# A change to a kernel

A Trainium2 kernel in raw Bass. Each change is traced through the code before it is run; then its result is given, and at the end why.

## The inputs

From the reference program:

~~~python
kernel_name = 'mk_pixart_resid_d2_seqx_r2_9dcc82'
~~~

The reference program's inputs, by name, type and shape:

~~~text
x: float32 [4, 2048, 512]
ctx_1024: float32 [4, 154, 512]
condB_tau: float32 [4]
fside_BxS2_0: float32 [4, 154]
L0_xcond_Wq: float32 [512, 512]
L0_xcond_bq: float32 [512]
L0_xcond_Wk: float32 [512, 512]
L0_xcond_bk: float32 [512]
L0_xcond_Wv: float32 [512, 512]
L0_xcond_bv: float32 [512]
L0_xcond_Wo: float32 [512, 512]
L0_xcond_bo: float32 [512]
L0_ffn_gate_weight: float32 [32, 512]
L0_ffn_gate_up_proj: float32 [32, 768, 512]
L0_ffn_down_proj: float32 [32, 512, 384]
L1_xcond_Wq: float32 [512, 512]
L1_xcond_bq: float32 [512]
L1_xcond_Wk: float32 [512, 512]
L1_xcond_bk: float32 [512]
L1_xcond_Wv: float32 [512, 512]
L1_xcond_bv: float32 [512]
L1_xcond_Wo: float32 [512, 512]
L1_xcond_bo: float32 [512]
L1_ffn_routing_token: float32 [512]
L1_ffn_light_gamma: float32 [512]
L1_ffn_light_w1: float32 [512, 256]
L1_ffn_light_b1: float32 [256]
L1_ffn_light_w2: float32 [256, 512]
L1_ffn_light_b2: float32 [512]
L1_ffn_heavy_gamma: float32 [512]
L1_ffn_heavy_w1: float32 [512, 2048]
L1_ffn_heavy_b1: float32 [2048]
L1_ffn_heavy_w2: float32 [2048, 512]
L1_ffn_heavy_b2: float32 [512]
~~~

## The kernel

This version passes the check below. Parts that the changes do not touch are left out, as marked.

~~~python
from contextlib import ExitStack
import math
import concourse.bass as bass
from concourse import mybir
F32 = mybir.dt.float32
F32R = mybir.dt.float32r
BF16 = mybir.dt.bfloat16
I32 = mybir.dt.int32
ALU = mybir.AluOpType
ACT = mybir.ActivationFunctionType
AX = mybir.AxisListType.X
P = 128
B, SEQ, D = 4, 2048, 512
NTOK = B * SEQ
KEYS = 154
KTAIL = KEYS - P
# ... lines 17 to 23 stand in the diff
NG = NTOK // GTOK
NT = NTOK // P
E, F, CAP, TOPK = 32, 384, 512, 8
# ... lines 27 to 31 left out
LIGHT, HEAVY = 256, 2048
HC = HEAVY // P
XW = D + E
# ... lines 35 to 40 stand in the diff
    def __init__(self, nc, ctx, tag, names):
        self.by = {n: nc.alloc_semaphore(f"{tag}_{n}") for n in names.split()}
        def give_back():
# ... lines 44 to 60 left out
def constants(nc, ctx, c):
    c["ident"] = ctx.enter_context(nc.sbuf_tensor("ident", [P, P], F32))
    c["ps"] = ctx.enter_context(nc.psum_tensor("ps", [P, 8, 512], F32))
    with ExitStack() as own:
# ... lines 65 to 67 left out
        def _(pool):
            pool.memset(c["ident"][:], 0.0).then_inc(s["zero"], 1)
            pool.wait_ge(s["zero"], 1)
            pool.affine_select(out=c["ident"][:], in_=c["ident"][:], compare_op=ALU.not_equal, fill=1.0,
                               base=0, pattern=[[-1, P]], channel_multiplier=1)
def reached(engine, sem, value):
    if not (isinstance(value, int) and value <= 0):
        engine.wait_ge(sem, value)
def context_view(c):
    return c["pr"][:].rearrange("p k h n -> p (k h n)").rearrange("p (k b n) -> p k b n", k=DC, b=B)
def kv_tables(nc, ctx, tag, c=None):
    def sb(name, shape, dt=F32):
        return ctx.enter_context(nc.sbuf_tensor(f"{tag}_{name}", shape, dt))
# ... lines 81 to 88 left out
    k["vm"], k["vt"] = sb("vm", [P, B, D]), sb("vt", [B * KTAIL, D])
# ... lines 90 to 99 left out
def key_rows(scr, l):
    return scr[f"kst{l}"].rearrange("b r (h g n) -> r b h g n", h=HG, n=KEYS)
def store_keys(sp, scr, l, k, half, s):
    two = slice(2 * half, 2 * half + 2)
    for h in range(HG):
        r = slice(DK * h, DK * (h + 1))
        for at, rows_of in ((0, k["high"]), (DK, k["high"]), (2 * DK, k["low"])):
            sp.dma_start(key_rows(scr, l)[at:at + DK, two, h], rows_of[r, two].bitcast(F32)).then_inc(s["stored"], 16)
def store_values(sp, scr, l, k, half, s):
# ... lines 109 to 118 stand in the diff
    pe.wait_ge(ctx_in, 16)
    for j in range(KV_JOBS):
# ... lines 121 to 125 left out
        if j == KV_JOBS - 1:
            pe.wait_ge(s["tail"], 1)
        for i in range(DC):
            if j < 8:
                n, half = j % 4, j // 4
# ... lines 131 to 135 left out
            else:
                mm = pe.matmul(ps[0:B * KTAIL, bank, :], k["tailT"][:, i, :], k["wv"][:, i, :],
                               start=(i == 0), stop=(i == DC - 1))
        mm.then_inc(s["matmul"], 1)
def key_value_phase(nc, a, scr, c):
    with ExitStack() as ctx:
        def sb(name, shape, dt=F32):
            return ctx.enter_context(nc.sbuf_tensor(f"kv_{name}", shape, dt))
# ... lines 144 to 150 stand in the diff
        block = ctx.enter_context(nc.Block())
        @block.sync
        def _(sp):
# ... lines 154 to 157 left out
                sp.dma_start(c["x_turn"][:, t, :], rows(a["x"], 0)[:, t, :]).then_inc(c["x_first"][t], 16)
            sp.dma_start(c["x_sum"][:], a["WqT0"].rearrange("(k p) n -> p k n", p=P)).then_inc(c["wq_first"], 16)
# ... lines 160 to 166 stand in the diff
            sp.wait_ge(s["dlow"], 1)
            for l in range(2):
                for r, rows_of in ((3 * DK, dhigh), (3 * DK + 1, dlow)):
                    sp.dma_start(scr[f"kst{l}"][:, r, :].rearrange("b (h n) -> h b n", n=KEYS),
                                 rows_of[0:HEADS].bitcast(F32)).then_inc(s["cleared"], 16)
            for half in range(2):
                sp.wait_ge(s["evacuated"], 8 + 2 * half + 2)
                store_values(sp, scr, 0, k, half, s)
            sp.wait_ge(s["cleared"], 16 * 6)
            sp.wait_ge(s["evacuated"], KV_JOBS)
            store_tails(sp, scr, 0, k, s)
            sp.wait_ge(s["stored"], KV_STORED)
# ... lines 179 to 183 left out
        def _(act):
            act.wait_ge(s["ctx_in"], 16)
            act.copy(k["tailT"][:].rearrange("p k (b n) -> p k b n", b=B), k["ctxT"][:, :, :, P:KEYS]).then_inc(s["tail"], 1)
        @block.vector
        def _(dve):
            dve.memset(zero[:], 0.0).then_inc(s["zeroed"], 1)
            dve.wait_ge(s["tau_in"], 32)
            dve.tensor_scalar(k["tau"][:], k["tau"][:], 1.0 / math.sqrt(DK), None, ALU.mult).then_inc(s["scaled"], 1)
            dve.wait_ge(s["scaled"], 1)
            for j in range(KV_JOBS):
                bank = j % 8
                if j == 8:
                    dve.wait_ge(s["delta_in"], 16)
                    dve.tensor_scalar(delta[:], delta[:], 1.0 / math.sqrt(DK), None, ALU.mult).then_inc(s["dscaled"], 1)
# ... lines 198 to 203 left out
                if j < 8:
                    n, half = j % 4, j // 4
                    two = slice(2 * half, 2 * half + 2)
                    for b in (2 * half, 2 * half + 1):
                        dve.tensor_scalar(k["kf"][:, j % 2, b % 2, :], ps[:, bank, (b % 2) * KEYS:(b % 2 + 1) * KEYS],
                                          k["bk"][:, n:n + 1], k["tau"][:, b:b + 1], ALU.add, ALU.mult).then_inc(s["kf"], 1)
# ... lines 210 to 214 left out
                elif j < 12:
                    op = dve.tensor_tensor(k["vm"][:, j - 8, :], ps[:, bank, :], k["bv"][:], ALU.add)
                else:
                    op = dve.tensor_tensor(k["vt"][:], ps[0:B * KTAIL, bank, :], k["bv"][0:B * KTAIL, :], ALU.add)
                op.then_inc(s["evacuated"], 1)
def token_phase(nc, l, a, scr, c, x_in, x_rows):
    gate = l == 0
    with ExitStack() as ctx:
        def sb(name, shape, dt=F32):
            return ctx.enter_context(nc.sbuf_tensor(f"t{l}_{name}", shape, dt))
# ... lines 225 to 234 stand in the diff
        qT = sb("qT", [P, 2, D])
# ... lines 236 to 245 stand in the diff
        if gate:
            zT = sb("zT", [P, TG, D])
            wg = sb("wg", [P, DC, E])
            part = sb("part", [P, GTOK])
# ... lines 250 to 253 left out
            ssq, rn, score = sb("ssq", [P, TG]), sb("rn", [P, TG]), sb("score", [P, TG])
        ps = c["ps"]
# ... lines 256 to 267 stand in the diff
        flat = ps[:].rearrange("p b n -> p (b n)")
        STACK = 16 * 3 * HG
# ... lines 270 to 281 stand in the diff
        QH = (25, 1, 10, 15) if gate else (23, 2, 8, 15)
        LOG = 31
        SX = (0, 1, 1, 5) if gate else (0, 1, 3, 4)
        NX = (7, 7, 7, 7) if gate else (6, 7, 8, 11)
        SS = (14, 17, 24, 29) if gate else (13, 21, 28, 31)
        NZ = (0, 0, 1, 1) if gate else (3, 7, 10, 13)
# ... lines 288 to 295 stand in the diff
        PART = 29
        SQ = (8, 13, 14, 22)
# ... lines 298 to 317 left out
                body(n, n % 2, 0 <= n - 2 < NG, 0 <= n - 1 < NG, 0 <= n < NG, n + 1 < NG, n + 2 < NG, (n - 1) // PER, n // PER)
        def x_bank(j, k):
# ... lines 320 to 325 stand in the diff
            return (T_BANK, 0, 1, 2)[k] if last(j) else T_BANK
        def z_of(j):
            return z if gate or j < NG - 1 else c["z_last"]
        def o_slot(par, k):
            return 2 * par + k if k < 2 else 2 + k
        def load_keys(sp, j, g):
            b = j // PER
            reached(sp, s["scored"], UNITS * (j - 1) + TG * (g + 1) if j else 0)
            sp.dma_start(kst[:, g, :].bitcast(F32).rearrange("r (h n) -> r h n", h=HG),
                         key_rows(scr, l)[:, b, :, g, :]).then_inc(s[f"k_in{g}"], 16)
        def load_values(sp, j, g):
# ... lines 337 to 343 stand in the diff
                for t in range(TG):
                    sp.dma_start(x[:, t, :], rows(x_in, 0)[:, t, :]).then_inc(s[f"x_first{t}"], 16)
# ... lines 346 to 348 left out
            for g in range(GROUPS):
                load_keys(sp, 0, g)
            for g in range(GROUPS):
# ... lines 352 to 357 left out
            def stack_up(j, n):
                sp.wait_ge(s["q_high"], DC * j + n + 1)
                for at in (0, 2 * DK) if (j, n) != (0, 0) else (0,):
                    for h in range(HG):
                        sp.dma_start(stack[at:at + DK, HG * (n % 2) + h, :].bitcast(F32),
                                     qhigh[h * DK:(h + 1) * DK, n % 2, :].bitcast(F32)).then_inc(s[f"stacked{n}"], 16)
                sp.wait_ge(s["q_low"], DC * j + n + 1)
                for h in range(HG):
                    sp.dma_start(stack[DK:2 * DK, HG * (n % 2) + h, :].bitcast(F32),
                                 qlow[h * DK:(h + 1) * DK, n % 2, :].bitcast(F32)).then_inc(s[f"stacked{n}"], 16)
# ... lines 368 to 387 left out
            def store_x(j):
                sp.wait_ge(s["resid"], TG * (j + 1))
# ... lines 390 to 393 left out
            def first_layer(i, par, prev2, prev, cur, nxt, nxt2, before, batch):
                if i == NG:
                    sp.wait_ge(s["xnT_mm"], DC * NG)
                    sp.dma_start(x[:], a["WkT1"].rearrange("(k p) n -> p k n", p=P)).then_inc(c["key_weights_in"], 16)
                    sp.wait_ge(s["p_mm"], UNITS * NG)
# ... lines 399 to 427 left out
            def second_layer(i, par, prev2, prev, cur, nxt, nxt2, before, batch):
# ... lines 429 to 452 left out
                if prev:
# ... lines 454 to 460 left out
            sp.wait_ge(s["x_stored"], 16 * NG)
        @block.gpsimd
# ... lines 463 to 472 stand in the diff
                pool.wait_ge(s[kind + "_ve"], n + 1)
                pool.tensor_tensor(rstd[:, which, :], ve[:, which, :], half[:],
# ... lines 475 to 478 left out
            def query_low(j, n):
                pool.wait_ge(s["q_high"], DC * j + n + 1)
                pool.tensor_tensor(qlow[:, n % 2, :], qT[:, n % 2, :], qhigh[:, n % 2, :].bitcast(F32),
                                   ALU.subtract).then_inc(s["q_low"], 1)
# ... lines 483 to 493 stand in the diff
                        if k == AHEAD:
                            rstd_of(0, "x", 0)
# ... lines 496 to 501 left out
                    pool.memset(stack[3 * DK:KROWS, :, :].bitcast(F32), 1.0).then_inc(s["ones"], 1)
# ... lines 503 to 505 left out
                for st in range(UNITS):
# ... lines 507 to 509 left out
                    for at in (2 * st, 2 * st + 1):
# ... lines 511 to 519 left out
                        if at == RN and prev2 and not gate:
                            pool.wait_ge(s["ssq_c"], i - 1)
                            pool.tensor_tensor(rn[:], ssq[:], half[:], ALU.pow).then_inc(s["rn"], 1)
# ... lines 523 to 532 left out
        def _(dve):
            def statistics(which, kind, n, src, tiles):
                for t in tiles:
                    dve.bn_stats(stat[:, which, t, :], src[:, t, :]).then_inc(s[kind + "_stats"], 1)
# ... lines 537 to 540 left out
                for t in range(TG):
                    dve.bn_aggr(mv[:, which, t, :], stat[:, which, t, :]).then_inc(s[kind + "_mv"], 1)
            def normed(which, kind, n, src, dst, done, tiles):
                dve.wait_ge(s[kind + "_rstd"], n + 1)
                for t in tiles:
                    dve.tensor_scalar(dst[:, t, 0:D], src[:, t, :], mv[:, which, t, 0:1],
                                      rstd[:, which, t:t + 1], ALU.subtract, ALU.mult).then_inc(s[done], 1)
            if gate:
                dve.memset(tick[:], 0.0).then_inc(s["logit"], 1)
            def maximum(i, u):
                dve.wait_ge(s["scored"], UNITS * i + u + 1)
                at = BASE[u % 2]
                dve.tensor_reduce(negmax[:, u, :],
                                  flat[:, at:at + HG * APART].rearrange("p (h n) -> p h n", h=HG)[:, :, 0:KEYS],
                                  AX, ALU.max, negate=True).then_inc(s["negmax"], 1)
            def query_high(j, n):
                dve.wait_ge(s["q_out"], DC * j + n + 1)
                if n >= 2:
                    dve.wait_ge(s[f"stacked{n - 2}"], STACK * (j + 1))
                else:
                    reached(dve, s[f"stacked{n + 2}"], STACK * j)
# ... lines 562 to 568 stand in the diff
                if t == 0:
                    reached(dve, s["pv"], GROUPS * i + g - 1)
                dve.tensor_copy(pTm[:, g % 2, :, t * P:(t + 1) * P],
                                ps[:, 4, :].rearrange("p (h n) -> p h n", h=HG)).then_inc(s["pTm"], 1)
            def residual(j, t):
                dve.wait_ge(s["proj"], TG * j + t + 1)
# ... lines 575 to 577 left out
                dve.tensor_tensor(xs[:, t, :], ps[:, o_bank(j, t), :], xbo[:, t, :], ALU.add).then_inc(s["resid"], 1)
            def x_low(j, k):
                dve.wait_ge(s["xnT_high"], DC * j + k + 1)
                dve.tensor_tensor(xnT[1][:, k, :], ps[:, x_bank(j, k), :], xnT[0][:, k, :].bitcast(F32),
                                  ALU.subtract).then_inc(s["xnT_low"], 1)
# ... lines 583 to 589 stand in the diff
                if k == 0:
                    reached(dve, s["part_mm"], j)
                dve.tensor_copy(zT[:, k, :], ps[:, z_bank(j, k), :]).then_inc(s["zT_dve"], 1)
            def logits(j):
                dve.wait_ge(s["side_mm"], j + 1)
                reached(dve, s["side_out"], j)
                dve.tensor_reduce(logit[:], ps[:, T_BANK, :].rearrange("p (t k e) -> p t e k", k=DC, e=E),
# ... lines 597 to 607 left out
            def dot(j, t):
                reached(dve, s["dot"], TG * j + t)
                dve.tensor_tensor_reduce(out=junk[:], in0=z_of(j)[:, t, 0:D], in1=rt[:], scale=1.0,
                                         scalar=0.0, op0=ALU.mult, op1=ALU.add,
                                         accum_out=score[:, t:t + 1]).then_inc(s["dot"], 1)
            def turn(i, par, prev2, prev, cur, nxt, nxt2, before, batch):
# ... lines 614 to 616 left out
                for at in range(2 * UNITS):
# ... lines 618 to 658 left out
                    if at in SS and prev:
                        t = SS.index(at)
                        dve.wait_ge(s["resid"], TG * (i - 1) + t + 1)
# ... lines 662 to 671 left out
                    if prev2 and not gate:
# ... lines 673 to 676 left out
                        if at == SSQ:
                            dve.wait_ge(s["ssq"], TG * (i - 1))
                            dve.tensor_scalar(ssq[:], ssq[:], 1e-24, 1.0 / D, ALU.max, ALU.mult).then_inc(s["ssq_c"], 1)
# ... lines 680 to 685 left out
        def _(act):
            def query_out(j, n):
                act.wait_ge(s["q_mm"], DC * j + n + 1)
                reached(act, s["q_low"], DC * j + n - 1)
                act.activation(qT[:, n % 2, :], ps[:, A_BANK, :], ACT.Identity,
                               bias=bq[:, n:n + 1]).then_inc(s["q_out"], 1)
# ... lines 692 to 702 stand in the diff
                if t == 0:
                    reached(act, s["pv"], GROUPS * i + g - 1)
                act.copy(pTm[:, g % 2, :, t * P:(t + 1) * P],
                         ps[:, 4, :].rearrange("p (h n) -> p h n", h=HG)).then_inc(s["pTm"], 1)
            def x_turned(j, k):
                act.wait_ge(s["xnT_mm"], DC * j + k + 1)
                reached(act, s["q_mm"], DC * j)
                act.copy(xnT[0][:, k, :], ps[:, x_bank(j, k), :]).then_inc(s["xnT_high"], 1)
            def z_turned(j, k):
# ... lines 712 to 714 left out
                act.copy(zT[:, k, :], ps[:, z_bank(j, k), :]).then_inc(s["zT_act"], 1)
            def part_out(j):
                act.wait_ge(s["part_mm"], j + 1)
                reached(act, s["side_mm"], j)
                act.copy(part[:], ps[:, T_BANK, :]).then_inc(s["part"], 1)
            def square(j, t):
# ... lines 721 to 725 left out
                act.activation(junk2[:], z_of(j)[:, t, 0:D], ACT.Square,
                               accum_out=ssq[:, t:t + 1]).then_inc(s["ssq"], 1)
# ... lines 728 to 731 left out
            def weight_high(w, raw, k, name):
                act.copy(w[0][:, k, :], raw[:, k, 0:D]).then_inc(s[name], 1)
            def turn(i, par, prev2, prev, cur, nxt, nxt2, before, batch):
# ... lines 735 to 741 left out
                for at in range(2 * UNITS):
# ... lines 743 to 745 left out
                    if at % 2 and cur:
                        act.wait_ge(s["negmax"], UNITS * i + u + 1)
                        reached(act, s["p_mm"], UNITS * i + u - 3)
# ... lines 749 to 756 stand in the diff
                    for v, later in zip(PA, PL):
                        if at == 2 * v + 7 + later and cur:
                            p_out(i, v)
                    if at in PT[:3] and cur:
                        p_tail_out(i, PT.index(at))
                    if at in OO[:2] and cur:
                        o_out(i, par, OO.index(at))
                    if at in OO[2:] and prev:
                        o_out(i - 1, 1 - par, OO.index(at))
                    if at == PT[3] and prev:
                        p_tail_out(i - 1, GROUPS - 1)
                    if at == QO[0] and nxt:
# ... lines 769 to 771 left out
                        if not cur:
                            act.wait_ge(s["q_high"], 1)
                            for h in range(HG):
                                act.dma_start(stack[2 * DK:3 * DK, h, :].bitcast(F32),
                                              qhigh[h * DK:(h + 1) * DK, 0, :].bitcast(F32)).then_inc(s["stacked0"], 16)
# ... lines 777 to 794 left out
        def _(pe):
            ident = c["ident"]
# ... lines 797 to 800 left out
            def scores(i, u, batch):
                g, t = u // TG, u % TG
                if t == 0:
                    pe.wait_ge(s[f"k_in{g}"], 16 * batch + 16)
                    pe.wait_ge(s[f"stacked{g}"], STACK * i + STACK)
                reached(pe, s["exped"], UNITS * i + u - 1)
                for n in range(HG):
                    h = (n + 1 + SHARED[u % 2]) % HG
                    at = BASE[u % 2] + h * APART
                    if n == HG - 1:
                        reached(pe, s["shared"], UNITS * i + u)
                    mm = pe.matmul(flat[:, at:at + KEYS], stack[:, HG * (g % 2) + h, t * P:(t + 1) * P],
                                   kst[:, g, h * KEYS:(h + 1) * KEYS], start=True, stop=True)
                mm.then_inc(s["scored"], 1)
            def p_transposes(i, v):
# ... lines 816 to 837 stand in the diff
                    pe.wait_ge(s["xnT_low"], DC * j + chunks[-1] + 1)
                if 0 in chunks:
                    if n >= 2:
                        pe.wait_ge(s["q_out"], DC * j + n)
                    elif prev:
                        pe.wait_ge(s["resid"], TG * (j - 1) if n else TG * (j - 1) - 1)
                    else:
                        reached(pe, s["q_out"], DC * j + n)
                for k in chunks:
                    mm = product(pe, ps[:, A_BANK, :], [w[:, k, n * P:(n + 1) * P] for w in wq],
                                 [v[:, k, :] for v in xnT], k == 0, k == DC - 1)
                if DC - 1 in chunks:
                    mm.then_inc(s["q_mm"], 1)
            def project(j, par, t, chunks, cur, nxt):
                if 0 in chunks:
                    if t and last(j):
                        pe.wait_ge(s["exped"], UNITS * NG)
                    elif t == 3 and nxt:
                        pe.wait_ge(s["q_out"], DC * (j + 2) + 1)
                    elif t:
                        pe.wait_ge(s["resid"], TG * j + t)
                    else:
                        if cur:
                            pe.wait_ge(s["q_out"], DC * (j + 1) + 4)
                        else:
                            pe.wait_ge(s["resid"], TG * j)
                        pe.wait_ge(s["oT_out"], GROUPS * j + 2)
                elif t == 0:
                    pe.wait_ge(s["oT_out"], GROUPS * j + GROUPS)
# ... lines 867 to 869 left out
                if DC - 1 in chunks:
                    mm.then_inc(s["proj"], 1)
# ... lines 872 to 908 left out
            def turn(i, par, prev2, prev, cur, nxt, nxt2, before, batch):
# ... lines 910 to 914 left out
                def streamed(st):
# ... lines 916 to 918 left out
                    if first in O_AT and prev:
                        project(i - 1, 1 - par, O_AT[first], chunks, cur, nxt)
                    if first in Q_NEXT and nxt:
                        query(i + 1, Q_NEXT[first], chunks, prev)
                if isinstance(i, int) and i == 1:
                    pe.wait_ge(s["wo_low"], DC)
                for at in range(2 * UNITS):
                    st = at // 2
                    if at % 2 == 0:
                        if isinstance(i, int) and i == -1 and st in Q_NEXT and Q_NEXT[st] == 0:
                            pe.wait_ge(s["wq_low"], DC)
                        if cur:
# ... lines 931 to 936 stand in the diff
                        values(i - 1, V.index(at), before)
                    if at in X and nxt:
                        x_turn(i + 1, X.index(at), prev2)
                    if at in Z and gate and prev2:
                        z_turn(i - 2, Z.index(at), cur, nxt)
# ... lines 942 to 952 left out
def expert_slots_phase(nc, a, scr, c):
    BIG = 65536.0
    HB = 4
    with ExitStack() as ctx:
        def sb(name, shape, dt=F32):
            return ctx.enter_context(nc.sbuf_tensor(f"r_{name}", shape, dt))
# ... lines 959 to 969 left out
        zero = sb("zero", [P, CC, XW])
        table, base = c["table"], c["base"]
        ps = c["ps"]
# ... lines 973 to 978 left out
        def _(sp):
# ... lines 980 to 983 left out
            sp.dma_start(scr["xw"][NTOK:NTOK + CAP, :].rearrange("(c p) d -> p c d", p=P),
                         zero[:]).then_inc(s["put"], 16)
            sp.dma_start(scr["x1"][NTOK:NTOK + CAP, :].rearrange("(c p) d -> p c d", p=P),
                         zero[:, :, 0:D]).then_inc(s["put"], 16)
            for half in range(2):
                sp.wait_ge(s["lowered"], 4 * half + 4)
                store_keys(sp, scr, 1, k, half, s)
            for half in range(2):
                sp.wait_ge(s["valued"], 2 * half + 2)
# ... lines 993 to 996 left out
            sp.wait_ge(s["stored"], KV_STORED)
        @block.gpsimd
        def _(pool):
# ... lines 1000 to 1023 left out
            for j in range(8):
                n, half = j % 4, j // 4
# ... lines 1026 to 1030 left out
        def _(act):
            act.wait_ge(s["shifted"], 1)
            act.activation(prob[:], prob[:], ACT.Exp).then_inc(s["exped"], 1)
            act.activation(edge[:], edge[:], ACT.Exp).then_inc(s["exped"], 1)
            act.wait_ge(c["context_in"], 16)
            act.copy(k["tailT"][:].rearrange("p k (b n) -> p k b n", b=B), k["ctxT"][:, :, :, P:KEYS]).then_inc(s["tail"], 1)
            act.wait_ge(s["tau_in"], 32)
            act.mul(k["tau"][:], k["tau"][:], 1.0 / math.sqrt(DK)).then_inc(s["scaled"], 1)
# ... lines 1039 to 1042 left out
            for j in range(8):
                n, half = j % 4, j // 4
# ... lines 1045 to 1052 left out
                act.copy(k["high"][:, two, n, :], k["kf"][:, j % 4]).then_inc(s["khigh"], 1)
# ... lines 1054 to 1146 left out
def expert_phase(nc, a, scr, c):
    with ExitStack() as ctx:
        def sb(name, shape, dt=F32):
            return ctx.enter_context(nc.sbuf_tensor(f"e_{name}", shape, dt))
        def operands(name, shape, q=""):
            return [ctx.enter_context(nc.sbuf_tensor(f"e_{name}_{part}{q}", shape, F32R, align_bytes=OPERAND_ALIGN))
# ... lines 1153 to 1169 left out
        ps = c["ps"]
# ... lines 1171 to 1373 left out
        def _(pe):
# ... lines 1375 to 1399 left out
            def expert(e, q, first, last, ahead):
                pe.wait_ge(s["wgu_low"], DC * e + DC)
                pe.wait_ge(s["xT"], DC * e + DC)
                for f in range(FC):
# ... lines 1404 to 1408 left out
                    for part in range(2):
                        for k in range(DC):
                            col = part * F + f * P
# ... lines 1412 to 1442 left out
def mixed_phase(nc, a, scr, c, out):
    LC = LIGHT // P
    R = P // B
    C = SEQ // R
# ... lines 1447 to 1450 left out
    DIGIT, WAYS = 3, 8
# ... lines 1452 to 1454 left out
    with ExitStack() as ctx:
        def sb(name, shape, dt=F32):
            return ctx.enter_context(nc.sbuf_tensor(f"l_{name}", shape, dt))
        def operands(name, shape):
            return [ctx.enter_context(nc.sbuf_tensor(f"l_{name}_{part}", shape, F32R, align_bytes=OPERAND_ALIGN))
# ... lines 1460 to 1467 left out
        flat = sb("flat", [NT, P])
# ... lines 1469 to 1476 left out
        lower, count, total, kind = (sb("lower", [P, WAYS - 1, C]), sb("count", [P, WAYS - 1]), sb("total", [P, WAYS]),
                                     sb("kind", [P, WAYS]))
        edge, need, pre, got1 = (sb(n, [P, 1]) for n in ("edge", "need", "pre", "got1"))
        same, before = sb("same", [P, P]), sb("before", [P, R])
        prior = sb("prior", [P, R])
        pick = sb("pick", [P, B, P])
        batch = sb("batch", [P, B])
        row, col = sb("row", [P, 1]), sb("col", [P, C])
# ... lines 1485 to 1489 left out
        ps = c["ps"]
# ... lines 1491 to 1580 left out
        def _(dve):
# ... lines 1582 to 1601 left out
            def routing():
# ... lines 1603 to 1608 left out
                for i in range(ROUNDS):
                    dve.wait_ge(s["exped"], 2 * i + 2)
                    for n in range(SIZES[i]):
# ... lines 1612 to 1614 left out
                        else:
                            link(dve.scalar_tensor_tensor(kept[:], share[:], cap[:], ex[:], ALU.mult, ALU.min,
                                                          accum_out=part[:]))
# ... lines 1618 to 1744 left out
            dve.tensor_copy(flat[:], ps[0:NT, SIDE, 0:P]).then_inc(s["flat"], 1)
# ... lines 1746 to 1925 left out
def heavy_phase(nc, a, scr, c, out):
    RING = 3
    with ExitStack() as ctx:
        def sb(name, shape, dt=F32):
            return ctx.enter_context(nc.sbuf_tensor(f"h_{name}", shape, dt))
# ... lines 1931 to 1939 left out
        ps = c["ps"]
# ... lines 1941 to 1989 left out
        def _(dve):
# ... lines 1991 to 1999 left out
            def transposed(b, k):
                dve.wait_ge(s["x_mm"], DC * b + k + 1)
                reached(dve, s["xT"], DC * b + k)
                dve.tensor_scalar(xg[:], ps[:, 6 + k % 2, :], c["hgam"][:, k:k + 1], None,
                                  ALU.mult).then_inc(s["xg"], 1)
# ... lines 2005 to 2009 left out
            def biased(b, tiles):
                for n in tiles:
                    dve.wait_ge(s["yb"], CC * b + n + 1)
                    dve.scalar_tensor_tensor(y[b % 2][:, n, :], c["hb2"][:], one[:, b % 2, n:n + 1], y[b % 2][:, n, :],
                                             ALU.mult, ALU.add).then_inc(s["y"], 1)
# ... lines 2015 to 2018 left out
            def batch(b, j, q):
# ... lines 2020 to 2023 left out
                dve.tensor_scalar(rest[:, q], ex[:, q], -1.0, 1.0, ALU.mult, ALU.add).then_inc(s["rest"], 1)
# ... lines 2025 to 2043 left out
        def _(act):
# ... lines 2045 to 2052 left out
            def batch(b, j, q):
                act.wait_ge(s["val"], b + 1)
                act.activation(ex[:, q], val[:, q], ACT.Exp).then_inc(s["ex"], 1)
                for f in range(HC):
# ... lines 2057 to 2059 left out
                    act.activation(h[:, f % 2, :], ps[:, 4 + f % 2, :], ACT.Gelu,
                                   bias=c["hb1"][:, f:f + 1]).then_inc(s["h"], 1)
# ... lines 2062 to 2066 left out
        def _(pe):
# ... lines 2068 to 2079 left out
            def batch(b, j, q):
# ... lines 2081 to 2107 left out
            turns(pe, batch)
def build(nc, a, out):
    scr = {}
# ... lines 2111 to 2117 stand in the diff
    scr["scores"] = nc.dram_tensor("scores_dram", (NTOK,), F32).ap()
    with ExitStack() as ctx:
        c = {}
# ... lines 2121 to 2125 left out
        with ExitStack() as part:
# ... lines 2127 to 2129 left out
            with ExitStack() as gating:
# ... lines 2131 to 2133 left out
                c["pr"] = gating.enter_context(nc.sbuf_tensor("c_pr", [P, 4, HG, KEYS], F32))
# ... lines 2135 to 2203 left out
~~~

## The check

Each version is built for the chip and then run in the instruction-level simulator with its race detector on. The run must end, and the outputs must be finite and agree with the reference within bounds. A version can fail by a data race, a semaphore race, a deadlock, NaN or inf, wrong values, a read of memory that it has not written, or a refusal by the build. The simulator fills memory that was never written with NaN and refuses most reads of bytes that still belong to an earlier tile. The race detector takes semaphore waits and drains, with what follows from them, as order. Queue order serves between TensorE's matmuls and transposes, except in the row-tile case below; on another engine it does not order a compute instruction's write after an earlier compute instruction's read, whatever the distance. It also counts as data races, when nothing orders them, two engines on one PSUM bank and 32-partition quadrant, reads included; two matmuls from different row tiles of one tiling mode into one bank and quadrant; and two Pool instructions in which different Q7 cores both read or both write the same 16 partitions, the cores being counted from each operand's start partition. A wait on an engine's compute instruction covers its earlier compute instructions. Most reads of SBUF or PSUM bytes last written under another tensor's name are refused, padding included.

## Change 1, to the kernel above

~~~diff
--- before.py
+++ after.py
@@ -17,7 +17,7 @@
 HEADS, DK = 16, 32
 HG = P // DK
 GROUPS = HEADS // HG
-TROWS = HG * KTAIL
+PROWS, HIGH = 2 * KTAIL, P // 2
 DC = D // P
 TG = 4
 GTOK = TG * P
@@ -35,6 +35,7 @@
 XS = D + 4
 EPS = 1e-5
 UNITS = TG * GROUPS
+HALF = GTOK // 2
 KROWS = 3 * DK + 2
 OPERAND_ALIGN = 2048
 class Sems:
@@ -109,10 +110,12 @@
     two = slice(2 * half, 2 * half + 2)
     sp.dma_start(scr[f"vm{l}"][two].rearrange("b p d -> p b d"), k["vm"][:, two]).then_inc(s["stored"], 16)
 def store_tails(sp, scr, l, k, s):
-    for h in range(HG):
-        sp.dma_start(scr[f"vt{l}"].rearrange("b (n h) (g e d) -> h (b n) g e d", h=HG, e=HG, d=DK)[h, :, :, h, :],
-                     k["vt"][:].rearrange("n (g e d) -> n g e d", e=HG, d=DK)[:, :, h, :]).then_inc(s["stored"], 16)
-KV_STORED = 16 * (2 * 3 * HG + 2 + HG)
+    for b in range(B):
+        for e in range(2):
+            sp.dma_start(scr[f"vt{l}"][b, e * KTAIL:(e + 1) * KTAIL, :].rearrange("n (q e d) -> n q e d", e=2, d=DK)[:, :, e, :],
+                         k["vt"][b * KTAIL:(b + 1) * KTAIL, :].rearrange("n (q e d) -> n q e d", e=2, d=DK)[:, :, e, :]
+                         ).then_inc(s["stored"], 16)
+KV_STORED = 16 * (2 * 3 * HG + 2 + 2 * B)
 KV_JOBS = 13
 def kv_products(pe, ps, k, s, banks, freed, wk_in, ctx_in):
     pe.wait_ge(wk_in, 16)
@@ -144,7 +147,7 @@
         k = kv_tables(nc, ctx, "kv")
         delta = sb("delta", [P, B, KEYS])
         dhigh, dlow = (sb(f"delta_{part}", [P, B, KEYS], F32R) for part in ("high", "low"))
-        zero = sb("zero", [TROWS, D])
+        zero = sb("zero", [PROWS, D])
         ps = c["ps"]
         s = Sems(nc, ctx, "kv", "zeroed ctx_in wk_in wv_in tau_in delta_in tail scaled dscaled dhigh dlow kf khigh matmul "
                               "evacuated cleared stored")
@@ -160,7 +163,7 @@
             sp.wait_ge(s["zeroed"], 1)
             for l in range(2):
                 sp.dma_start(scr[f"vt{l}"].rearrange("b t d -> t b d"),
-                             zero[:].unsqueeze(1).to_broadcast([TROWS, B, D])).then_inc(s["cleared"], 16)
+                             zero[:].unsqueeze(1).to_broadcast([PROWS, B, D])).then_inc(s["cleared"], 16)
             for half in range(2):
                 sp.wait_ge(s["evacuated"], 4 * half + 4)
                 store_keys(sp, scr, 0, k, half, s)
@@ -225,10 +228,11 @@
         def operands(name, shape):
             return [ctx.enter_context(nc.sbuf_tensor(f"t{l}_{name}_{part}", shape, F32R, align_bytes=OPERAND_ALIGN))
                     for part in ("high", "low")]
+        negmax, stat = sb("negmax", [P, UNITS, HG]), sb("stat", [P, 2, TG, 6])
         wq, wo = operands("wq", [P, DC, D]), operands("wo", [P, DC, D])
         bq, bo = sb("bq", [P, DC]), sb("bo", [P, D])
         kst = sb("kst", [KROWS, GROUPS, HG * KEYS], F32R)
-        vm, vt = sb("vm", [P, D]), sb("vt", [TROWS, D])
+        vm, vt = sb("vm", [P, D]), sb("vt", [HIGH + PROWS, D])
         x, xbo = c["x_turn"] if gate else sb("x", [P, TG, D]), sb("xbo", [P, TG, D])
         xnT, oT = operands("xnT", [P, DC, D]), operands("oT", [P, 6, D])
         qhigh, qlow = (sb(f"q_{part}", [P, 2, D], F32R) for part in ("high", "low"))
@@ -236,10 +240,9 @@
         stack = sb("stack", [KROWS, 2 * HG, D], F32R)
         xs = c["x_sum"]
         pr = c["pr"] if gate else sb("pr", [P, 4, HG, KEYS])
-        tails = sb("tails", [P, 4, TROWS])
-        pTm, pTt = sb("pTm", [P, 2, HG, D]), sb("pTt", [TROWS, D])
-        negmax, total, inv = (sb(n, [P, UNITS, HG]) for n in ("negmax", "total", "inv"))
-        stat, mv = sb("stat", [P, 2, TG, 6]), sb("mv", [P, 2, TG, 2])
+        tails = sb("tails", [P, 8 * (HIGH + PROWS) + HIGH - PROWS])
+        pTm, pTt = sb("pTm", [P, 2, HG, D]), sb("pTt", [HIGH + PROWS, D])
+        total, mv = sb("total", [P, UNITS, HG]), sb("mv", [P, 2, TG, 2])
         ve, rstd = sb("ve", [P, 2, TG]), sb("rstd", [P, 2, TG])
         half, eps, tick = (sb(n, [P, TG]) for n in ("half", "eps", "tick"))
         z = sb("z", [P, TG, D if gate else XS])
@@ -256,12 +259,12 @@
         s = Sems(nc, ctx, f"t{l}",
                  "w_in wo_in wq_high wq_low wo_high wo_low k_in0 k_in1 k_in2 k_in3 v_in0 v_in1 v_in2 v_in3 x_first0 x_first1 x_first2 x_first3 x_in xbo_in ready ones x_stored z_stored "
                  "stacked0 stacked1 stacked2 stacked3 x_stats x_mv x_ve x_rstd xn xbo xnT_mm xnT_high xnT_low "
-                 "q_mm q_out q_high q_low scored negmax shared exped inv normed p_mm pTm pTt pv oT_high oT_out proj resid "
+                 "q_mm q_out q_high q_low scored negmax shared exped inv normed p_mm tail_mm pTm pTt pv oT_high oT_out proj resid "
                  "s_stats s_mv s_ve s_rstd xl z z_mm zT_dve zT_act side_mm side_out top "
                  "ssq ssq_c rn score dot part_mm part logit")
         block = ctx.enter_context(nc.Block())
         W_IN = 16 * 3
-        T_BANK, A_BANK, B_BANK = 3, 6, 7
+        T_BANK, A_BANK, O_BANKS = 3, 7, slice(5, 7)
         FILL, AHEAD = (38, 2) if gate else (68, DC)
         FIRST = (T_BANK, 0, 1, 2)
         APART, BASE, SHARED = 170, (2, 854), (3, 0)
@@ -270,12 +273,13 @@
         PER = NG // B
         Q_NEXT, Q_OWN = {10: 0, 14: 1}, {0: 2, 2: 3}
         O_AT = {4: 0, 6: 1, 8: 2, 12: 3}
-        V = (15, 24, 2, 7) if gate else (15, 23, 3, 6)
+        V = (15, 24, 2, 7) if gate else (15, 23, 1, 7)
+        TT = (12, 20, 30, 5) if gate else (12, 20, 29, 5)
         X = (12, 14, 18, 20) if gate else (12, 16, 18, 20)
         Z = (3, 5, 8, 22)
         GP = 28
         GT = 30
-        OL = (23, 30, 4, 9) if gate else (17, 27, 5, 9)
+        OL = (18, 27, 4, 9) if gate else (17, 26, 3, 9)
         RES = (12, 16, 20, 27)
         XL = (14, 15, 19, 22) if gate else (15, 18, 19, 21)
         ZD = (4, 11)
@@ -288,8 +292,8 @@
         DOT = (15, 21, 22, 24)
         SSQ = 23
         SCO = 26
-        PT = (11, 19, 28, 3) if gate else (11, 19, 27, 4)
-        OO = (16, 26, 2, 7) if gate else (15, 24, 4, 7)
+        PT = (12, 20, 30, 5) if gate else (12, 20, 29, 5)
+        OO = (16, 25, 2, 7) if gate else (15, 24, 2, 7)
         QO = (24, 0, 2, 6) if gate else (22, 0, 3, 7)
         XT = (11, 14, 18, 19) if gate else (12, 16, 17, 20)
         ZA = (5, 24)
@@ -320,6 +324,10 @@
             return FIRST[k] if isinstance(j, int) and j == 0 else T_BANK
         def last(j):
             return isinstance(j, int) and j == NG - 1
+        def place(h, t):
+            return h if t < TG // 2 else (h + 2) % HG
+        def halves(v):
+            return v.rearrange("p (b n) -> p b n", b=2)
         def o_bank(j, t):
             return (A_BANK, 0, 1, 2)[t] if last(j) else A_BANK
         def z_bank(j, k):
@@ -337,7 +345,9 @@
             b = j // PER
             reached(sp, s["pv"], GROUPS * (j - 1) + g + 1 if j else 0)
             sp.dma_start(vm[:, g * P:(g + 1) * P], scr["vm%d" % l][b, :, g * P:(g + 1) * P]).then_inc(s[f"v_in{g}"], 16)
-            sp.dma_start(vt[:, g * P:(g + 1) * P], scr["vt%d" % l][b, :, g * P:(g + 1) * P]).then_inc(s[f"v_in{g}"], 16)
+            for r in (0, HIGH):
+                sp.dma_start(vt[r:r + PROWS, g * P:(g + 1) * P],
+                             scr["vt%d" % l][b, :, g * P:(g + 1) * P]).then_inc(s[f"v_in{g}"], 16)
         @block.sync
         def _(sp):
             if not gate:
@@ -463,10 +473,11 @@
         def _(pool):
             pool.memset(half[:], -0.5).then_inc(s["ready"], 1)
             pool.memset(eps[:], EPS).then_inc(s["ready"], 1)
+            pool.memset(tails[:], 0.0).then_inc(s["ready"], 1)
             if not gate:
                 pool.memset(z[:, :, D:XS], 0.0).then_inc(s["ready"], 1)
                 pool.memset(c["z_last"][:, :, D:XS], 0.0).then_inc(s["ready"], 1)
-            pool.wait_ge(s["ready"], 2 if gate else 4)
+            pool.wait_ge(s["ready"], 3 if gate else 5)
             def rstd_of(which, kind, n):
                 pool.wait_ge(s[kind + "_mv"], TG * n + TG)
                 pool.tensor_tensor(ve[:, which, :], mv[:, which, :, 1], eps[:], ALU.add).then_inc(s[kind + "_ve"], 1)
@@ -483,11 +494,16 @@
             def normalize(i, v):
                 reached(pool, s["inv"], UNITS * i + v + 1)
                 main, tail = pr[:, v % 4, :, 0:P], pr[:, v % 4, :, P:KEYS]
-                pool.tensor_tensor(main, main, inv[:, v, :].unsqueeze(2).to_broadcast([P, HG, P]),
+                pool.tensor_tensor(main, main, total[:, v, :].unsqueeze(2).to_broadcast([P, HG, P]),
                                    ALU.mult).then_inc(s["normed"], 1)
-                pool.tensor_tensor(tails[:, v % 4, :].rearrange("p (n h) -> p h n", h=HG), tail,
-                                   inv[:, v, :].unsqueeze(2).to_broadcast([P, HG, KTAIL]),
-                                   ALU.mult).then_inc(s["normed"], 1)
+                if v % TG == 0:
+                    reached(pool, s["tail_mm"], GROUPS * i + v // TG - 1)
+                at = (HIGH + PROWS) * (v % 8)
+                for_pairs = tails[:, at:at + P].rearrange("p (q m) -> p q m", q=2)[:, :, 0:PROWS]
+                pool.tensor_tensor(for_pairs.rearrange("p q (e n) -> p q e n", e=2),
+                                   tail.rearrange("p (q e) n -> p q e n", q=2),
+                                   total[:, v, :].rearrange("p (q e) -> p q e", q=2).unsqueeze(3)
+                                   .to_broadcast([P, 2, 2, KTAIL]), ALU.mult).then_inc(s["normed"], 1)
             def turn(i, par, prev2, prev, cur, nxt, nxt2, before, batch):
                 if isinstance(i, int) and i == -1:
                     for k in range(DC):
@@ -562,7 +578,7 @@
                 high_of(dve, qhigh[:, n % 2, :], qT[:, n % 2, :]).then_inc(s["q_high"], 1)
             def inverse(i, v):
                 dve.wait_ge(s["exped"], UNITS * i + v + 1)
-                dve.reciprocal(inv[:, v, :], total[:, v, :]).then_inc(s["inv"], 1)
+                dve.reciprocal(total[:, v, :], total[:, v, :]).then_inc(s["inv"], 1)
             def p_out(i, v):
                 g, t = v // TG, v % TG
                 dve.wait_ge(s["p_mm"], UNITS * i + v + 1)
@@ -583,7 +599,7 @@
             def o_low(i, par, g):
                 dve.wait_ge(s["oT_high"], GROUPS * i + g + 1)
                 k = o_slot(par, g)
-                dve.tensor_tensor(oT[1][:, k, :], ps[:, B_BANK, :], oT[0][:, k, :].bitcast(F32),
+                dve.tensor_tensor(halves(oT[1][:, k, :]), ps[:, O_BANKS, 0:HALF], halves(oT[0][:, k, :]).bitcast(F32),
                                   ALU.subtract).then_inc(s["oT_out"], 1)
             def z_turned(j, k):
                 dve.wait_ge(s["z_mm"], DC * j + k + 1)
@@ -692,11 +708,11 @@
             def o_out(i, par, g):
                 act.wait_ge(s["pv"], GROUPS * i + g + 1)
                 reached(act, s["proj"], TG * (i - 1) if g < 2 else TG * i)
-                act.copy(oT[0][:, o_slot(par, g), :], ps[:, B_BANK, :]).then_inc(s["oT_high"], 1)
+                act.copy(halves(oT[0][:, o_slot(par, g), :]), ps[:, O_BANKS, 0:HALF]).then_inc(s["oT_high"], 1)
             def p_tail_out(i, g):
-                act.wait_ge(s["p_mm"], UNITS * i + TG * (g + 1))
+                act.wait_ge(s["tail_mm"], GROUPS * i + g + 1)
                 reached(act, s["pv"], GROUPS * i + g)
-                act.copy(pTt[:], ps[0:TROWS, 5, :]).then_inc(s["pTt"], 1)
+                act.copy(pTt[:], ps[0:HIGH + PROWS, 5, :]).then_inc(s["pTt"], 1)
             def p_out(i, v):
                 g, t = v // TG, v % TG
                 act.wait_ge(s["p_mm"], UNITS * i + v + 1)
@@ -749,8 +765,9 @@
                         for n in range(HG):
                             h = (n + SHARED[u % 2]) % HG
                             col = BASE[u % 2] + h * APART
-                            op = act.activation(pr[:, u % 4, h, :], flat[:, col:col + KEYS], ACT.Exp,
-                                                bias=negmax[:, u, h:h + 1], accum_out=total[:, u, h:h + 1])
+                            to = place(h, u % TG)
+                            op = act.activation(pr[:, u % 4, to, :], flat[:, col:col + KEYS], ACT.Exp,
+                                                bias=negmax[:, u, h:h + 1], accum_out=total[:, u, to:to + 1])
                             if n == 0:
                                 op.then_inc(s["shared"], 1)
                         op.then_inc(s["exped"], 1)
@@ -816,22 +833,34 @@
                 g, t = v // TG, v % TG
                 pe.wait_ge(s["normed"], 2 * (UNITS * i + v + 1))
                 reached(pe, s["pTm"], UNITS * i + v)
-                if t == 0:
-                    reached(pe, s["pTt"], GROUPS * i + g)
                 for h in range(HG):
-                    pe.transpose(ps[:, 4, h * P:(h + 1) * P], pr[:, v % 4, h, 0:P], ident[:])
-                pe.transpose(ps[0:TROWS, 5, t * P:(t + 1) * P], tails[:, v % 4, :],
-                             ident[:]).then_inc(s["p_mm"], 1)
+                    mm = pe.transpose(ps[:, 4, h * P:(h + 1) * P], pr[:, v % 4, place(h, t), 0:P], ident[:])
+                mm.then_inc(s["p_mm"], 1)
+            def tail_transposes(i, g):
+                pe.wait_ge(s["normed"], 2 * (UNITS * i + TG * g + TG))
+                reached(pe, s["oT_out"], GROUPS * i + g)
+                for t in range(TG):
+                    at = (HIGH + PROWS) * ((TG * g + t) % 8)
+                    mm = pe.transpose(ps[0:HIGH + PROWS, 5, t * P:(t + 1) * P], tails[:, at:at + HIGH + PROWS], ident[:])
+                mm.then_inc(s["tail_mm"], 1)
             def values(i, g, batch):
-                pe.wait_ge(s[f"v_in{g}"], 32 * batch + 32)
+                pe.wait_ge(s[f"v_in{g}"], 48 * batch + 48)
                 reached(pe, s["oT_out"], GROUPS * i + g)
                 pe.wait_ge(s["pTm"], UNITS * i + TG * (g + 1))
                 pe.wait_ge(s["pTt"], GROUPS * i + g + 1)
-                pe.matmul(ps[:, B_BANK, :], vt[:, g * P:(g + 1) * P], pTt[:], start=True, stop=False,
-                          skip_group_check=True)
-                for h in range(HG):
-                    mm = pe.matmul(ps[h * DK:(h + 1) * DK, B_BANK, :], vm[:, g * P + h * DK:g * P + (h + 1) * DK],
-                                   pTm[:, g % 2, h, :], start=False, stop=True, skip_group_check=True)
+                for half in range(2):
+                    for q in range(2):
+                        r = HIGH * (q if half == 0 else 1 - q)
+                        pe.matmul(ps[HIGH * q:HIGH * (q + 1), 5 + half, 0:HALF],
+                                  vt[r:r + PROWS, g * P + HIGH * q:g * P + HIGH * (q + 1)],
+                                  pTt[r:r + PROWS, half * HALF:(half + 1) * HALF], start=True, stop=False,
+                                  skip_group_check=True)
+                for half in range(2):
+                    for h in range(HG):
+                        mm = pe.matmul(ps[h * DK:(h + 1) * DK, 5 + half, 0:HALF],
+                                       vm[:, g * P + h * DK:g * P + (h + 1) * DK],
+                                       pTm[:, g % 2, h, half * HALF:(half + 1) * HALF], start=False, stop=True,
+                                       skip_group_check=True)
                 mm.then_inc(s["pv"], 1)
             def query(j, n, chunks, prev):
                 if n == 0:
@@ -931,6 +960,10 @@
                             scores(i, st, batch)
                     else:
                         streamed(st)
+                    if at in TT[:3] and cur:
+                        tail_transposes(i, TT.index(at))
+                    if at == TT[3] and prev:
+                        tail_transposes(i - 1, GROUPS - 1)
                     if at in V[:2] and cur:
                         values(i, V.index(at), batch)
                     if at in V[2:] and prev:
@@ -2111,7 +2144,7 @@
     for l in range(2):
         scr[f"kst{l}"] = nc.dram_tensor(f"kst{l}_dram", (B, KROWS, HEADS * KEYS), F32).ap()
         scr[f"vm{l}"] = nc.dram_tensor(f"vm{l}_dram", (B, P, D), F32).ap()
-        scr[f"vt{l}"] = nc.dram_tensor(f"vt{l}_dram", (B, TROWS, D), F32).ap()
+        scr[f"vt{l}"] = nc.dram_tensor(f"vt{l}_dram", (B, PROWS, D), F32).ap()
     scr["x1"] = nc.dram_tensor("x1_dram", (NTOK + CAP, D), F32).ap()
     scr["xw"] = nc.dram_tensor("xw_dram", (NTOK + CAP, XW), F32).ap()
     scr["xs"] = nc.dram_tensor("xs_dram", (NTOK, XS), F32).ap()
~~~

### Trace

1. Hunks in order.
   - `TROWS` (104) becomes `PROWS` = 52, `HIGH` = 64; new `HALF` = 256.
   - `store_tails` makes 2·B = 8 DMAs instead of 4; `KV_STORED` follows.
   - `zero` and its broadcast have 52 rows.
   - `negmax` and `stat` are allocated earlier; `vt` and `pTt` have 116 rows; `tails` is [128, 940]; `inv` is gone.
   - New semaphore `tail_mm`; `A_BANK` 6→7; `B_BANK` gives way to `O_BANKS` = 5:7.
   - Tables `V, TT, OL, PT, OO` change; helpers `place`, `halves`.
   - `load_values` issues three DMAs per group (wait 48).
   - Pool clears `tails`; `ready` 3/5.
   - `normalize` writes paired tails; `inverse` works in place on `total`.
   - `o_low`, `o_out`, `p_tail_out`, exp, `p_transposes`, new `tail_transposes`, `values`, PE turn.
   - DRAM `vt{l}` has 52 rows.

2. Storing tails. `k["vt"]` rows are b·26+n. For (b, e), source rows b·26..b·26+25 viewed [26, 8, 32] go to DRAM rows e·26.., same columns. Other columns stay zero from `zero`, whose waits `s["cleared"], 16 * 6` count 2 layers × (1+2) = 6 DMAs. Stored count: keys 2·3·4 = 24, values 2, tails 8, total 34, equal to `KV_STORED`/16.

3. Loading. Two copies of the 52 rows land at 0 and 64, plus `vm`: 48 per batch, matching `48 * batch + 48`. The overwrite of both copies follows the `pv` wait at the head of `load_values`. PE reads only `vt[r:r + PROWS]`, so rows 52–63 are never read unwritten.

4. `tails` extents. Slot start is 116·(v%8); the view spans 128, the last being 812+128 = 940, which is the width. Written are at..at+51 and at+64..at+115. The transpose reads at..at+115, so columns 52–63 come from the Pool memset. Is that ordered before PE? Pool waits `ready`, then normalizes, then PE waits `normed`. Ready counts: half, eps, tails = 3; two z memsets make 5. Operand shapes [128,2,2,26] have three free dims and stay in SBUF, legal for Pool.

5. `tails` reuse. Group g uses slots 0–3 or 4–7 by parity; 16 units per turn keep that parity across turns. Before unit 8, the wait is `tail_mm` ≥ 4i+1: group 0 transposed. Before unit 0 of turn i+1 it is 4i+3: group 2, the last holder of slots 0–3. At i=0 the values −1 and 0 are skipped, and no earlier reader exists.

6. In-place `total`. Could ACT's next `accum_out` overwrite a reciprocal still being read by Pool? ACT waits `p_mm` ≥ 16(i+1)+u−3, so unit u of turn i has been transposed; that transpose waited `normed` ≥ 2·(16i+u+1), covering both Pool reads. DVE's reciprocal is before Pool through `inv`. The same chain protects `pr[:, u % 4]`, including the tail columns, whose second Pool op also increments `normed`.

7. Head placement. For t<2 slot = h; for t≥2 slot = (h+2)%4. `total` and `pr` use the same slot, and the main transposes read `place(h, t)` back into column block h. Tail row block q at 64q holds slots 2q, 2q+1: heads 2q, 2q+1 in half 0 and heads 2(1−q).. in half 1. `r = HIGH * (q if half == 0 else 1 - q)` picks exactly those rows; `vt` row e·26+n is nonzero only in columns of parity e. Values are right.

8. PSUM flags. Tail matmuls with `start=True`: bank 5 gets q=0 (quadrants 0,1) from row tile 0 and q=1 (quadrants 2,3) from row tile 64; bank 6 the reverse. Is this a row-tile conflict? The two row tiles hit different quadrants in each bank. The Trainium skill's PSUM page says `first_mm` clears bits only in the written bank × quadrants, so q=1 does not clear q=0. The main matmuls then add with `start=False` on the same 256 columns.

9. Is tail-then-main ordered from row tile 64? The main matmul has K=128 and occupies all rows, overlapping that tile, and is in another tiling mode; the Trainium skill states that MATMULs start and complete in program order. The row-tile exception concerns tiles of one mode, so this pair is not that conflict. K=52 at partitions 0/64 with outputs at 0/64 has aligned tile positions.

10. Bank 5 has two uses. `tail_transposes(g)` waits `oT_out` ≥ 4i+g, so `o_low(g-1)` has read banks 5,6; ACT's `o_out` precedes through `oT_high`. The removed `pTt` wait: `oT_out` ≥ 4i+g implies `values(g-1)`, which waited `pTt` ≥ 4i+g. ACT copies after `tail_mm`; `values(g)` waits `pTt` ≥ 4i+g+1 before writing bank 5. `pTt` itself is protected by `pv` ≥ 4i+g. All 116 rows of bank 5 are written by the four transposes. Bank 7 now serves queries and projections alone on the printed lines of `token_phase`.

11. Evacuation shapes: `ps[:, O_BANKS, 0:HALF]` is [128,2,256], matching `halves`. DVE has one PSUM input, one SBUF input. Token order 256·half+n agrees with `pTt` and `pTm` slices.

12. Deadlock, gate layer. PE: tail 0 at 12, values 15; ACT copy 12, `o_out` 16; DVE 18; tail 1 at 20; values 24; 25; 27; tail 2 at 30; ACT 30; next turn values 2 at 2, `o_out` 2, `o_low` 4, tail 3 at 5, ACT 5, values 7, 7, 9. Each consumer follows its producer.

13. Second layer: 12, 15, 15, 17; 20, 23, 24, 26; 29, then 1, 2, 3; 5, 7, 7, 9. `values(2)` at 1 needs `pTm` through unit 11, copied in the turn before. Pool's `tail_mm` waits look two groups back, so PE is not held by Pool in a ring. Exact positions of `p_transposes`, `normalize` and DVE's copies are left out; the old tail schedule already required groups' transposes near 11, 19, 27/28, 3/4, and the new points are later.

14. Space. `tails` grows 1664→3760 B, `inv` returns 256 B, so +1840 B per partition, with `negmax` and `stat` (448 B) moved ahead of the 2048-aligned operands. The total cannot be formed from the printed lines. Any remaining uses of removed names, and a bank named by number, would also lie in left-out lines.

15. Weighing: no fault follows from the printed lines. The riskiest access is bank 5 shared by tail transposes and value products, closed by `reached(pe, s["oT_out"], GROUPS * i + g)` with the `pTt` wait. Next are the mixed tile modes and the unseen space sum. The forecast is that the version should pass.

Verdict before the run: it passes the check (chance of passing: 77 in 100).

### Result

The version passed the check. It also gave the right result on a Trainium2 chip.

## Why change 1 passed

A near version produced NaN or inf:

~~~text
NonfiniteError: ps has 6144 nan elements, 10.344827586206897%
~~~

From that version to this one:

~~~diff
--- before.py
+++ after.py
@@ -265,5 +265,5 @@
         block = ctx.enter_context(nc.Block())
         W_IN = 16 * 3
-        T_BANK, A_BANK, O_BANKS = 3, 6, slice(5, 8, 2)
+        T_BANK, A_BANK, O_BANKS = 3, 7, slice(5, 7)
         FILL, AHEAD = (38, 2) if gate else (68, DC)
         FIRST = (T_BANK, 0, 1, 2)
@@ -474,8 +474,9 @@
             pool.memset(half[:], -0.5).then_inc(s["ready"], 1)
             pool.memset(eps[:], EPS).then_inc(s["ready"], 1)
+            pool.memset(tails[:], 0.0).then_inc(s["ready"], 1)
             if not gate:
                 pool.memset(z[:, :, D:XS], 0.0).then_inc(s["ready"], 1)
                 pool.memset(c["z_last"][:, :, D:XS], 0.0).then_inc(s["ready"], 1)
-            pool.wait_ge(s["ready"], 2 if gate else 4)
+            pool.wait_ge(s["ready"], 3 if gate else 5)
             def rstd_of(which, kind, n):
                 pool.wait_ge(s[kind + "_mv"], TG * n + TG)
@@ -851,5 +852,5 @@
                     for q in range(2):
                         r = HIGH * (q if half == 0 else 1 - q)
-                        pe.matmul(ps[HIGH * q:HIGH * (q + 1), 5 + 2 * half, 0:HALF],
+                        pe.matmul(ps[HIGH * q:HIGH * (q + 1), 5 + half, 0:HALF],
                                   vt[r:r + PROWS, g * P + HIGH * q:g * P + HIGH * (q + 1)],
                                   pTt[r:r + PROWS, half * HALF:(half + 1) * HALF], start=True, stop=False,
@@ -857,5 +858,5 @@
                 for half in range(2):
                     for h in range(HG):
-                        mm = pe.matmul(ps[h * DK:(h + 1) * DK, 5 + 2 * half, 0:HALF],
+                        mm = pe.matmul(ps[h * DK:(h + 1) * DK, 5 + half, 0:HALF],
                                        vm[:, g * P + h * DK:g * P + (h + 1) * DK],
                                        pTm[:, g % 2, h, half * HALF:(half + 1) * HALF], start=False, stop=True,
~~~

The easiest place to break is the padding inside `tails`. Each 116-column slot gets data only in columns 0–51 and 64–115, because `for_pairs` keeps `[:, :, 0:PROWS]`. Yet `tail_transposes` reads `tails[:, at:at + HIGH + PROWS]`, all 116, and `p_tail_out` copies `ps[0:HIGH + PROWS, 5, :]`. The line that keeps this right is `pool.memset(tails[:], 0.0).then_inc(s["ready"], 1)`. Pool's `ready` wait (3 or 5) and PE's `normed` wait order it ahead of the transposes.

The near version lacks that memset. Its message fits exactly: 6144 NaN at 10.3448 % means a read of 59392 = 116 × 512 elements of `ps`. The NaN part is 12 × 512, the pad rows 52–63 over four 128-column transposes. The message names `ps` but no instruction; `p_tail_out` is the likely reader, as its shape matches. The deciding rule is the checker's: memory never written holds NaN, and values on the way must be finite.

`values` reads only `pTt[r:r + PROWS]`, with r at 0 or 64, so the pad rows reach no product. That suggests stale padding would not alter a chip's outputs; the near version on a chip is not run. The bank change, 5 and 7 to 5 and 6, does not explain the count.

The trace in hindsight. Step 4 decided it: it listed the written columns, saw that "columns 52–63 come from the Pool memset", and closed the order with `ready` and `normed`. Recounted and holding: 34 stores, 6 clears, width 940, 48 per batch, +1840 B. The last step ranked bank 5 sharing as riskiest; the near run shows the padding broke there instead.

Step 13 rests partly on left-out lines, the positions of `p_transposes`, `normalize` and DVE's copies, and step 14 on an unseen space total. The passing build and run settle both doubts for this version, the row-tile doubt of steps 8 and 9 in the simulator, and the right chip result settles the values there.

To carry over. When a tile is padded so that its parts start at aligned partitions, compare the extents each transpose and copy reads with those written, and find the ordered write that fills the gap.
